# A change to a kernel

A Trainium2 kernel in raw Bass. Each change is traced through the code before it is run; then its result is given, and at the end why.

## The inputs

The reference program's inputs, by name, type and shape:

~~~text
x: float32 [16, 128, 256]
ctx_1024: float32 [16, 128, 256]
g_xattn: float32 [2]
g_ffn: float32 [2]
L0_xattn_Wq: float32 [256, 256]
L0_xattn_bq: float32 [256]
L0_xattn_Wk: float32 [256, 256]
L0_xattn_bk: float32 [256]
L0_xattn_Wv: float32 [256, 256]
L0_xattn_bv: float32 [256]
L0_xattn_Wo: float32 [256, 256]
L0_xattn_bo: float32 [256]
L0_ffn_shared_w1: float32 [512, 256]
L0_ffn_shared_w2: float32 [256, 512]
L0_ffn_expert_w1: float32 [8, 512, 256]
L0_ffn_expert_w2: float32 [8, 256, 512]
L0_ffn_router_w: float32 [8, 256]
L0_ffn_ln_gamma: float32 [256]
L0_ffn_ln_beta: float32 [256]
L1_xattn_gamma_media: float32 [256]
L1_xattn_beta_media: float32 [256]
L1_xattn_gamma_lat: float32 [256]
L1_xattn_beta_lat: float32 [256]
L1_xattn_Wq: float32 [256, 1024]
L1_xattn_bq: float32 [1024]
L1_xattn_Wkv: float32 [256, 2048]
L1_xattn_bkv: float32 [2048]
L1_xattn_Wo: float32 [1024, 256]
L1_xattn_bo: float32 [256]
L1_ffn_proj_w: float32 [8, 256]
L1_ffn_proj_b: float32 [8]
L1_ffn_expert_bias: float32 [8]
L1_ffn_fc1_w: float32 [8, 512, 256]
L1_ffn_fc1_b: float32 [8, 512]
L1_ffn_fc2_w: float32 [8, 256, 512]
L1_ffn_fc2_b: float32 [8, 256]
L1_ffn_sh1_w: float32 [1024, 256]
L1_ffn_sh1_b: float32 [1024]
L1_ffn_sh2_w: float32 [256, 1024]
L1_ffn_sh2_b: float32 [256]
~~~

## The kernel

This version passes the check below. Parts that the changes do not touch are left out, as marked.

~~~python
from contextlib import ExitStack
import concourse.bass as bass
from concourse import mybir
F32 = mybir.dt.float32
F32R = mybir.dt.float32r
BF16 = mybir.dt.bfloat16
I32 = mybir.dt.int32
U32 = mybir.dt.uint32
ALU = mybir.AluOpType
ACT = mybir.ActivationFunctionType
AX = mybir.AxisListType
P = 128
LN_EPS = 1e-5
PARTS3 = ((0, 0), (0, 1), (1, 0))
def at_least(eng, sem, value):
    if isinstance(value, int) and value <= 0:
        return
    eng.wait_ge(sem, value)
# ... lines 19 to 50 left out
        ins = dve.scalar_tensor_tensor(out=v[:, 0:twice], in0=a[:, 0:twice], scalar=LN_EPS, in1=v[:, 0:twice], op0=ALU.mult, op1=ALU.add)
# ... lines 52 to 65 left out
def program(nc, A, out):
    NB, S, D = A["x"].shape
    assert S == P and D == 256
    KD = D // P
    ctx = ExitStack()
    def sb(name, shape, dt=F32, where=ctx, side="left"):
        return where.enter_context(nc.sbuf_tensor(name, shape, dt, side=side))
    def ps(name, shape, dt=F32, where=ctx):
        return where.enter_context(nc.psum_tensor(name, shape, dt))
    def sem(name, where=ctx):
        return where.enter_context(nc.semaphore(name))
    with ctx:
        x_sb = sb("x_sb", [P, NB, D])
# ... lines 79 to 82 left out
        gates = sb("gates", [P, 4])
# ... lines 84 to 88 left out
        g = dict(nc=nc, A=A, sb=sb, ps=ps, sem=sem, NB=NB, D=D, KD=KD, x_sb=x_sb, ctx_sb=ctx_sb, ident=ident,
                 gates=gates, x_mean=x_mean, x_rstd=x_rstd, c_mean=c_mean, c_rstd=c_rstd,
                 x_stats=x_stats, c_stats=c_stats, nt=nt)
        cleared = set()
        with ExitStack() as over, ExitStack() as ahead, ExitStack() as early:
            NE, F, _ = A["L0_ffn_expert_w1"].shape
            KF = F // P
            m0 = dict(w1t=sb("m0_w1t", [P, NE + 1, KD, F], F32R, early), w2t=sb("m0_w2t", [P, NE + 1, KF, D], F32R, early),
# ... lines 97 to 100 left out
                      xg=nc.dram_tensor("m0_sorted", ((NB + NE) * P, D), F32, kind="Internal").ap())
            attention_0(**g, m0=m0, both=(stats[:], mean[:], rstd[:], [t[:] for t in nt2], NB))
            begun = mixture_0(**g, over=over, ahead=ahead, cleared=cleared, m0=m0)
# ... lines 104 to 111 left out
def attention_0(nc, A, sb, ps, sem, NB, D, KD, x_sb, ctx_sb, ident, gates, x_mean, x_rstd, c_mean, c_rstd,
                x_stats, c_stats, nt, m0, both):
    NH = 16
    HD = D // NH
    NG = 4
    NQK, NV = 3, 4
    NE, F = A["L0_ffn_expert_w1"].shape[:2]
    KF = F // P
    NHALF, NRAW = 2 * (NE + 1), 3
    w1t, w2t, s1, s2, ones, zeros, xg = (m0[n] for n in ("w1t", "w2t", "s1", "s2", "ones", "zeros", "xg"))
    with ExitStack() as c:
        W = {n: sb(f"a0_w{n}", [P, KD, D], F32, c) for n in "qkvo"}
        bqk = sb("a0_bqk", [P, 2, KD], F32, c)
        bv, bo = sb("a0_bv", [P, D], F32, c), sb("a0_bo", [P, D], F32, c)
# ... lines 126 to 137 left out
        nmax = sb("a0_nmax", [P, NG, NG], F32, c)
# ... lines 139 to 145 left out
        sums = [sb(f"t_sums{i}", [P, KF], F32, c) for i in range(2)]
# ... lines 147 to 152 left out
        psS = [ps(f"a0_psS{j}", [P, NG, P], F32, c) for j in range(2)]
# ... lines 154 to 166 left out
        def steps(do):
# ... lines 168 to 178 left out
        with nc.Block() as block:
# ... lines 180 to 261 left out
            def _(act):
# ... lines 263 to 287 left out
                def maxima(i):
                    act.wait_ge(s["nmt_done"], i + 1)
                    at_least(act, s["st_done"], 2 * i)
                    act.activation(nmT[:], psX[:, 0, :], ACT.Copy).then_inc(s["nmc_done"], 1)
                def exps(i, ph):
# ... lines 293 to 297 left out
                    ins.then_inc(s["exp_done"], 1)
# ... lines 299 to 306 left out
                def keep(h):
# ... lines 308 to 310 left out
                    act.activation(dst, psQ[:].rearrange("p a m t -> p (a m t)").bitcast(BF16), ACT.Copy).then_inc(s["kept"], 1)
                def keep_scale(h):
                    e = half(h)[0]
                    act.wait_ge(s["spread"], second(h) + 1)
                    act.activation(s2[:, e, :], psX[:, 0:2, :].rearrange("p a t -> p (a t)"), ACT.Copy).then_inc(s["s2_done"], 1)
# ... lines 316 to 334 left out
            def _(dve):
# ... lines 336 to 355 left out
                dve.tensor_copy(sel[:], pick[:, 0, :].unsqueeze(2).to_broadcast([P, NG, P])).then_inc(s["sel_done"], 1)
# ... lines 357 to 360 left out
                dve.tensor_scalar(bo[:], bo[:], gates[:, 0:1], None, ALU.mult).then_inc(s["bo_done"], 1)
                def normed(i):
                    at_least(dve, s["tx_done"], i - 1)
                    dve.tensor_scalar(xn[i % 2][:], x_sb[:, i, :], x_mean[:, i:i + 1], x_rstd[:, i:i + 1],
                                      ALU.subtract, ALU.mult).then_inc(s["xn_done"], 1)
                def values(i):
                    dve.wait_ge(s["v_done"], i + 1)
                    if i == 0:
                        dve.wait_ge(s["zeroed"], 1)
# ... lines 370 to 376 left out
                def maximum(i, ph):
# ... lines 378 to 381 left out
                    ins.then_inc(s["max_done"], 1)
                def split(i):
                    dve.wait_ge(s["max_done"], 2 * i + 2)
                    if i == 0:
                        dve.wait_ge(s["zeroed"], 1)
                    at_least(dve, s["nmt_done"], i)
                    dve.tensor_copy(nmw[:, :, 0:NG], nmax[:]).then_inc(s["nm_hi"], 1)
                    dve.wait_ge(s["nm_hi"], i + 1)
                    dve.tensor_tensor(nmw[:, :, NG:2 * NG], nmax[:], nmw[:, :, 0:NG].bitcast(F32), ALU.subtract).then_inc(s["nm_done"], 1)
                def heads_out(i):
                    dve.wait_ge(s["pv_done"], i + 1)
                    dve.reciprocal(rec[:], psO[:, 1, :, :]).then_inc(s["rec_done"], 1)
# ... lines 394 to 396 left out
                def residual(i):
                    dve.wait_ge(s["y_done"], i + 1)
                    dve.wait_ge(s["resid_done"], i + 1)
                    dve.scalar_tensor_tensor(out=x_sb[:, i, :], in0=psV[:, 1, :], scalar=gates[:, 0:1],
                                             in1=x_sb[:, i, :], op0=ALU.mult, op1=ALU.add).then_inc(s["x_done"], 1)
# ... lines 402 to 404 left out
                def magnitudes(h):
# ... lines 406 to 412 left out
                    dve.tensor_scalar(mag, sums[h % 2][:, 0:rows], 1.0 / width, 1e-5, ALU.mult, ALU.max).then_inc(s["mag_done"], 1)
# ... lines 414 to 458 left out
            def _(pe):
# ... lines 460 to 472 left out
                def value(i):
# ... lines 474 to 480 left out
                    ins.then_inc(s["v_done"], 1)
# ... lines 482 to 525 left out
                def weigh(i):
                    pe.wait_ge(s["exp_done"], 2 * i + 2)
                    pe.wait_ge(s["vs_done"], i + 1)
                    at_least(pe, s["o_done"], i)
                    if i == 0:
                        pe.wait_ge(s["zeroed"], 1)
# ... lines 532 to 600 left out
def mixture_0(nc, A, sb, ps, sem, NB, D, KD, x_sb, ctx_sb, ident, gates, x_mean, x_rstd, c_mean, c_rstd,
# ... lines 602 to 604 left out
    KF = F // P
    NT = NB + NE
# ... lines 607 to 609 left out
    yg = nc.dram_tensor("m0_expert_out", (NT * P, D), F32, kind="Internal").ap()
    n_sb = sb("m0_n", [P, NB, D], F32, over, "right")
    prob = sb("m0_prob", [P, NB], F32, over, "right")
    pos = sb("m0_pos", [P, NB], U32, over, "right")
    NH = A["L1_xattn_bq"].shape[0] // P
    weights = dict(bq=sb("a1_bq", [P, NH], F32, over, "right"), bk=sb("a1_bk", [P, NH], F32, over, "right"),
                   bv=sb("a1_bv", [P, NH], F32, over, "right"), bo=sb("a1_bo", [P, D], F32, over, "right"),
                   gam=sb("a1_gam", [P, 2, D], F32, over, "right"), bet=sb("a1_bet", [P, 2, D], F32, over, "right"))
    with ExitStack() as c:
        owner = sb("m0_owner", [P, NT], I32, c)
# ... lines 620 to 628 stand in the diff
    return dict(n_sb=n_sb, prob=prob, pos=pos, yg=yg, weights=weights, loaded=loaded)
def front_0(nc, sb, ps, sem, NB, NT, D, KD, KF, NE, x_sb, ident, gates, x_stats, x_mean, x_rstd, nt, normed_ahead, n_sb,
            prob, pos, owner, w1t, w2t, s1, s2, gamma, beta, router, ones, upper, xg, scattered, cleared):
    SH, NQ, PAIRS = NE, KF // 2, NB // 2
    SLOTS = 2
    with ExitStack() as c:
        hT = [sb(f"m0_hT{n}", [P, KD, NB, P], F32R, c) for n in ("hi", "lo")]
        g = [sb(f"s0_g{i}", [P, KF, 2 * P], F32, c) for i in range(2)]
        gs = [[sb(f"s0_g{n}{i}", [P, KF, 2 * P], F32R, c) for n in ("hi", "lo")] for i in range(2)]
# ... lines 638 to 640 left out
        logits, shifted, expd, match, hot, rank, tot = (sb(f"r0_{n}", [P, NB, NE], F32, c)
                                                        for n in "logits shifted exp match hot rank tot".split())
        pre = [sb(f"r0_pre{i}", [P, NB, NE], F32, c) for i in range(2)]
        top, which, posf = (sb(f"r0_{n}", [P, NB], F32, c) for n in "top which posf".split())
# ... lines 645 to 649 left out
        after, nown = sb("r0_after", [P, NT, NE], F32, c), sb("r0_nown", [P, NT], F32, c)
        psN = [ps(f"m0_psN{i}", [P, KD, 2, P], F32, c) for i in range(SLOTS)]
        psH = [[ps(f"s0_psH{i}{q}", [P, 2, 2 * P], F32, c) for q in range(NQ)] for i in range(2)]
        psY = [ps(f"s0_psY{i}", [P, 2, D], F32, c) for i in range(2)]
# ... lines 654 to 661 left out
        with nc.Block() as block:
# ... lines 663 to 735 left out
            def _(act):
                def stage_rows(i):
# ... lines 738 to 745 left out
                    act.activation(hT[0][:, :, pair(i), :], h[i % SLOTS][:], ACT.Copy).then_inc(s["h_hi"], 1)
                def silu(i, b, first=False):
# ... lines 748 to 755 left out
                    for q in range(NQ):
# ... lines 757 to 760 left out
                        act.activation(gs[b][0][:, own, :], g[b][:, own, :], ACT.Copy).then_inc(s["g_hi"], 1)
# ... lines 762 to 766 left out
                act.activation(expd[:], shifted[:], ACT.Exp).then_inc(s["exp_done"], 1)
# ... lines 768 to 771 left out
            def _(dve):
                k = Steps(dve, s["steps"])
                late = slice(normed_ahead, NB)
                norms = (x_stats[:, late, :], x_mean[:, late], x_rstd[:, late], [t[:, late] for t in nt], NB - normed_ahead)
                def row(b):
                    dve.tensor_scalar(n_sb[:, b, :], x_sb[:, b, :], x_mean[:, b:b + 1], x_rstd[:, b:b + 1],
                                      ALU.subtract, ALU.mult).then_inc(s["row_done"], 1)
# ... lines 779 to 782 left out
                def rows_in():
                    steps, ahead = norm_length(1), normed_ahead // 2
# ... lines 785 to 793 left out
                def choose():
# ... lines 795 to 802 left out
                    dve.tensor_tensor(shifted[:], logits[:], by_token(top[:]), ALU.subtract).then_inc(s["shifted_done"], 1)
# ... lines 804 to 824 left out
                def probabilities():
                    dve.wait_ge(s["exp_done"], 1)
# ... lines 827 to 829 left out
                def split(i, b, first=False):
                    for q in range(NQ):
                        own = slice(2 * q, 2 * q + 2)
                        dve.wait_ge(s["g_hi"], i * NQ + q + 1)
                        if not first and q == 0:
                            dve.wait_ge(s["down"], (i - 1) * 2)
                        dve.tensor_tensor(gs[b][1][:, own, :], g[b][:, own, :], gs[b][0][:, own, :].bitcast(F32), ALU.subtract)\
                           .then_inc(s["g_lo"], 1)
                def keep(i):
                    dve.wait_ge(s["added"], i)
                    for j in range(2):
                        dve.wait_ge(s["down"], i * 2 + j + 1)
                        dve.tensor_tensor(y[:, j, :], psY[j][:, 0, :], s2g[:], ALU.mult).then_inc(s["kept"], 1)
                    dve.wait_ge(s["kept"], i * 2 + 2)
                    dve.tensor_tensor(x_sb[:, bass.ds(i * 2, 2), :], x_sb[:, bass.ds(i * 2, 2), :], y, ALU.add).then_inc(s["added"], 1)
# ... lines 845 to 852 left out
                dve.tensor_scalar(s2g[:], s2[:, SH, :], gates[:, 2:3], None, ALU.mult).then_inc(s["s2g"], 1)
# ... lines 854 to 856 left out
                for j in range(2):
                    dve.tensor_tensor(y[:, j, :], psY[j][:, 0, :], s2g[:], ALU.mult).then_inc(s["kept"], 1)
                dve.wait_ge(s["kept"], 2)
                dve.tensor_tensor(x_sb[:, 0:2, :], x_sb[:, 0:2, :], y, ALU.add).then_inc(s["added"], 1)
# ... lines 861 to 870 left out
def expert_tiles(nc, sb, ps, sem, NB, NT, D, KD, KF, SH, s2, s1, w1t, w2t, gamma, beta, ident, owner,
                 xg, yg, scattered, A, weights, loaded):
    F = KF * P
    with ExitStack() as c:
# ... lines 875 to 877 left out
        hs = [[sb(f"e0_h{n}{i}", [P, KD, P], F32R, c) for n in ("hi", "lo")] for i in range(2)]
        u = [sb(f"e0_u{i}", [P, F], F32, c) for i in range(2)]
        g = [sb(f"e0_g{i}", [P, KF, P], F32, c) for i in range(2)]
        gs = [[sb(f"e0_g{n}{i}", [P, KF, P], F32R, c) for n in ("hi", "lo")] for i in range(2)]
# ... lines 882 to 885 left out
        psY = [ps(f"e0_psY{i}", [P, D], F32, c) for i in range(2)]
# ... lines 887 to 890 left out
        def steps(step):
# ... lines 892 to 895 left out
        with nc.Block() as block:
            @block.sync
            def _(sp):
# ... lines 899 to 903 left out
                def store(j):
                    sp.wait_ge(s["y_done"], j + 1)
                    sp.dma_start(yg.rearrange("(t p) d -> t p d", p=P)[j], y[j % 2][:]).then_inc(y_out[j % 2], 16)
                def load_weights(n):
                    NI = A["L1_xattn_Wq"].shape[1]
                    if n < 2:
                        own = slice(n * NI, (n + 1) * NI)
                        sp.dma_start(weights["kv"][:, :, own], A["L1_xattn_Wkv"].rearrange("(k p) n -> p k n", p=P)[:, :, own])\
                          .then_inc(loaded["kv"], 16)
                    elif n == 2:
                        sp.dma_start(weights["q"][:], A["L1_xattn_Wq"].rearrange("(k p) n -> p k n", p=P)).then_inc(loaded["q"], 16)
                    else:
                        sp.dma_start(weights["o"][:], A["L1_xattn_Wo"].rearrange("(h p) n -> p h n", p=P)).then_inc(loaded["o"], 16)
                def load_small():
                    NI = A["L1_xattn_Wq"].shape[1]
# ... lines 919 to 941 left out
            def _(pe):
# ... lines 943 to 949 left out
                def up(j):
                    b = j % 2
                    e = pe.value_load(owner[0:1, j:j + 1], min_val=0, max_val=SH - 1)
                    pe.wait_ge(s["split"], j + 1)
# ... lines 954 to 983 left out
            def _(act):
# ... lines 985 to 992 left out
                def up_out(j):
# ... lines 994 to 996 left out
                    act.activation(u[b][:], psH[b][:], ACT.Copy).then_inc(s["up_out"], 1)
# ... lines 998 to 1014 left out
            def _(dve):
                def split(j):
                    b = j % 2
                    dve.wait_ge(s["scaled"], j + 1)
                    at_least(dve, s["up"], j - 1)
                    k = Steps(dve, s["steps"], j)
                    k.step(dve.tensor_copy(hs[b][0][:], h[b][:]))
                    dve.tensor_tensor(hs[b][1][:], h[b][:], hs[b][0][:].bitcast(F32), ALU.subtract).then_inc(s["split"], 1)
                def split2(j):
# ... lines 1024 to 1028 left out
                    dve.tensor_tensor(gs[b][1][:], g[b][:], gs[b][0][:].bitcast(F32), ALU.subtract).then_inc(s["split2"], 1)
                def out(j):
# ... lines 1031 to 1034 left out
                    dve.tensor_tensor(y[b][:], psY[b][:], s2[:, e, :], ALU.mult).then_inc(s["y_done"], 1)
# ... lines 1036 to 1047 left out
def attention_1(nc, A, sb, ps, sem, NB, D, KD, x_sb, ctx_sb, ident, gates, x_mean, x_rstd, c_mean, c_rstd,
                x_stats, c_stats, nt, ahead, cleared, begun, m1, m):
    DH = 128
    NI = A["L1_xattn_Wq"].shape[1]
    NH = NI // DH
    PAIRS = NB // 2
    scale = float(DH) ** -0.5
    with ExitStack() as c:
        wq, wk = ([w[:, n, :].rearrange("p (k n) -> p k n", k=KD) for n in range(2)] for w in (m["w1"], m["w2"]))
        nw = [sb(f"a1_nw{n}", [P, KD, NH, D], F32R, c) for n in ("hi", "lo")]
        bq, bk, bv, bo, gam, bet = (begun["weights"][n] for n in "bq bk bv bo gam bet".split())
        centred = sb("a1_centred", [P, 2, D], F32, c)
# ... lines 1060 to 1066 stand in the diff
            dve.wait_ge(gathered[i], 16)
            dve.scalar_tensor_tensor(out=x_sb[:, i, :], in0=results[:, i, :], scalar=prob[:, i:i + 1],
                                     in1=x_sb[:, i, :], op0=ALU.mult, op1=ALU.add).then_inc(combined, 1)
        def norm(dve, b, n, centre, normed):
            for m_, (src, mean) in enumerate(((ctx_sb, c_mean), (x_sb, x_mean))):
                ins = dve.scalar_tensor_tensor(out=centred[:, m_, :], in0=src[:, b, :], scalar=mean[:, b:b + 1],
                                               in1=gam[:, m_, :], op0=ALU.subtract, op1=ALU.mult)
            ins.then_inc(centre, 1)
            dve.wait_ge(centre, n)
            for m_, rstd in enumerate((c_rstd, x_rstd)):
                ins = dve.scalar_tensor_tensor(out=kv[b % 2][:, m_, :], in0=centred[:, m_, :], scalar=rstd[:, b:b + 1],
                                               in1=bet[:, m_, :], op0=ALU.mult, op1=ALU.add)
            ins.then_inc(normed, 1)
            dve.wait_ge(normed, n)
        with ExitStack() as r:
            rawq, rawkv, rawo = (begun["weights"][n] for n in ("q", "kv", "o"))
# ... lines 1083 to 1091 stand in the diff
            with nc.Block() as block:
                @block.sync
                def _(sp):
                    sp.wait_ge(small_in, 128)
                @block.tensor
                def _(pe):
                    pe.wait_ge(kv_in, 32)
                    for j in range(NH // 2):
                        at_least(pe, s["v_done"], j - 1)
                        for t in range(2):
                            for a in range(KD):
                                cols = slice(NI + (2 * j + t) * DH, NI + (2 * j + t + 1) * DH)
# ... lines 1104 to 1120 stand in the diff
                    act.activation(flat(wq[0]), flat(rawq[:]), ACT.Copy, scale=scale).then_inc(s["q_hi"], 1)
                    act.wait_ge(kv_in, 32)
                    act.activation(wk[0], rawkv[:, :, 0:NI], ACT.Copy).then_inc(s["k_hi"], 1)
# ... lines 1124 to 1144 stand in the diff
                                             op0=ALU.mult, op1=ALU.subtract)
                    dve.wait_ge(s["k_hi"], 1)
                    dve.tensor_tensor(wk[1], rawkv[:, :, 0:NI], wk[0].bitcast(F32), ALU.subtract)
                    for i in range(READY):
                        combine(dve, i, s["combined"])
                    for i in range(READY):
                        dve.wait_ge(s["combined"], i + 1)
                        ins = dve.bn_stats(x_stats[:, i, :], x_sb[:, i, :])
                    ins.then_inc(s["stats_done"], 1)
                    dve.wait_ge(s["stats_done"], 1)
                    ready = (x_stats[:, 0:READY, :], x_mean[:, 0:READY], x_rstd[:, 0:READY], [t[:, 0:READY] for t in nt], 0)
                    for n in range(norm_length(0)):
                        k.step(norm_step(dve, n, *ready))
# ... lines 1158 to 1183 stand in the diff
        psU = [ps(f"a1_psU{i}", [P, KD, 2 * P], F32, c) for i in range(2)]
# ... lines 1185 to 1192 stand in the diff
        NORM_AT, TURN_AT, TOKENS_AT = {0: 0, 2: 1}, {3: 0, 5: 1}, {4: 0, 6: 1}
        def coming(n, table):
            h, pair = n % NH, n // NH + 1
            return 2 * pair + table[h] if h in table and n < NU and pair < PAIRS else None
        def turned_before(n):
            return 2 + sum(coming(m, TURN_AT) is not None for m in range(min(n, NU)))
        with nc.Block() as block:
            @block.sync
            def _(sp):
                with nc.allow_non_contiguous_dma(reason="a few hundred small parameters"):
                    for dst, src in ((m["b1"][:], A["L1_ffn_sh1_b"].rearrange("(k p) -> p k", p=P)),
                                     (m["b2s"][:], A["L1_ffn_sh2_b"].partition_broadcast(P)),
                                     (m["proj"][:], A["proj_T"].rearrange("(k p) e -> p k e", p=P)),
                                     (m["pb"][:], A["L1_ffn_proj_b"].partition_broadcast(P)),
                                     (m["eb"][:], A["L1_ffn_expert_bias"].partition_broadcast(P))):
                        sp.dma_start(dst, src).then_inc(s["m1_in"], 16)
                RT = 2 * NB // NE
# ... lines 1210 to 1217 stand in the diff
                sp.wait_ge(s["zeroed"], NE * 16)
                sp.wait_ge(s["m1_in"], 80)
            @block.tensor
            def _(pe):
                def turn_kv(b, probs_turned):
                    at_least(pe, s["normed"], b - 1)
                    at_least(pe, s["kv_lo"], b)
                    at_least(pe, s["pt_lo"], probs_turned)
                    for a in range(KD):
                        for m in range(2):
                            ins = pe.transpose(psT[:, a, m, :], kv[b % 2][:, m, a * P:(a + 1) * P], ident[:])
# ... lines 1229 to 1263 left out
                def weigh(ch):
                    gr, b = divmod(ch, 2)
                    pair = gr // (NH // 2)
                    pe.wait_ge(s["pt_lo"], 2 * gr + 2)
                    pe.wait_ge(s["tok_lo"], 2 * pair + b + 1)
                    at_least(pe, s["u_lo"], ch - 1)
                    for f in range(KD):
                        for m, (kt, (x, y)) in enumerate([(kt, xy) for kt in range(2) for xy in PARTS3]):
                            ins = pe.matmul(psU[b][:, f, :], tok[pair % 2][x][:, b, kt, f * P:(f + 1) * P],
                                            pT[gr % 2][y][:, b, kt, :, :].rearrange("p h t -> p (h t)"),
                                            start=(m == 0), stop=(m == 5))
                    ins.then_inc(s["u_done"], 1)
                def output(ch):
                    gr, b = divmod(ch, 2)
                    pair, j = divmod(gr, NH // 2)
# ... lines 1279 to 1284 stand in the diff
                                first = j == 0 and b == 0 and hh == 0 and f == 0 and (x, y) == PARTS3[0]
                                last = j == NH // 2 - 1 and hh == 1 and f == KD - 1 and (x, y) == PARTS3[2]
# ... lines 1287 to 1301 stand in the diff
                        output(n - LAG_Y)
                    if 0 <= n - LAG_U < NCH:
                        weigh(n - LAG_U)
                    if 0 <= n - LAG_T < NU:
                        turn(n - LAG_T, turned_before(n + 1))
            @block.scalar
            def _(act):
                def stage_kv(b):
                    pair, bb = divmod(b, 2)
                    act.wait_ge(s["kv_turned"], b + 1)
                    at_least(act, s["q_done"], (pair - 1) * NH)
                    act.activation(kvT[pair % 2][0][:, :, bb, :, :].rearrange("p a m t -> p a (m t)"),
                                   psT[:].rearrange("p a m t -> p a (m t)"), ACT.Copy).then_inc(s["kv_hi"], 1)
                def stage_tokens(b):
                    pair, bb = divmod(b, 2)
                    at_least(act, s["normed"], b - 1)
                    at_least(act, s["u_done"], (pair - 1) * NH)
                    act.activation(tok[pair % 2][0][:, bb, :, :], kv[b % 2][:], ACT.Copy).then_inc(s["tok_hi"], 1)
                def keys(n):
                    act.wait_ge(s["k_done"], n + 1)
                    at_least(act, s["s_done"], n - 1)
                    act.activation(k_[n % 2][0][:], psK[:], ACT.Identity, bias=bk[:, n % NH:n % NH + 1]).then_inc(s["k_hi"], 1)
                def queries(n):
                    act.wait_ge(s["q_done"], n + 1)
                    act.activation(q[n % 2][0][:], psQ[:], ACT.Identity, bias=bq[:, n % NH:n % NH + 1]).then_inc(s["q_hi"], 1)
                def exps(n):
# ... lines 1328 to 1335 stand in the diff
                    at_least(act, s["u_done"], 2 * gr - 2)
                    act.activation(pT[gr % 2][0][:, :, :, hh, :], psT[:], ACT.Copy).then_inc(s["pt_hi"], 1)
                def weigh(ch):
                    act.wait_ge(s["u_done"], ch + 1)
                    at_least(act, s["y_done"], ch - 1)
                    act.activation(u[ch % 2][0][:], psU[ch % 2][:], ACT.Copy).then_inc(s["u_hi"], 1)
                def round_weights(w):
# ... lines 1343 to 1357 stand in the diff
                        stage_kv(coming(n, TURN_AT))
                    if 0 <= n - LAG_U < NCH:
                        weigh(n - LAG_U)
                    if 0 <= n - LAG_T < NU:
                        turn(n - LAG_T)
                    if 0 <= n - NU - 1 < 2:
                        round_weights(n - NU - 1)
            @block.gpsimd
            def _(pool):
                recycle(nc, pool, cleared)
                pool.memset(m["ones"][:], 1.0).then_inc(s["m1_const"], 1)
                pool.wait_ge(s["m1_const"], 1)
# ... lines 1370 to 1382 stand in the diff
                    dve.wait_ge(s["kv_turned"], b - 1)
                    dve.wait_ge(s["tok_lo"], b - 1)
                    if b >= READY:
                        dve.wait_ge(s["links"], norm_length(0) * (1 if b < SOON else 2))
                    norm(dve, b, b - 1, s["centred"], s["normed"])
                def stage_kv(b):
# ... lines 1389 to 1391 left out
                    dve.tensor_tensor(lanes(kvT[pair % 2][1][:, :, bb, :, :]), lanes(psT[:]),
                                      lanes(kvT[pair % 2][0][:, :, bb, :, :]).bitcast(F32), ALU.subtract).then_inc(s["kv_lo"], 1)
                def keys(n):
                    dve.wait_ge(s["k_hi"], n + 1)
                    dve.scalar_tensor_tensor(out=k_[n % 2][1][:], in0=psK[:], scalar=bk[:, n % NH:n % NH + 1],
                                             in1=k_[n % 2][0][:].bitcast(F32), op0=ALU.add, op1=ALU.subtract).then_inc(s["k_lo"], 1)
                def queries(n):
                    dve.wait_ge(s["q_hi"], n + 1)
                    dve.scalar_tensor_tensor(out=q[n % 2][1][:], in0=psQ[:], scalar=bq[:, n % NH:n % NH + 1],
# ... lines 1401 to 1413 stand in the diff
                    dve.wait_ge(s["pt_hi"], n + 1)
                    dve.tensor_tensor(pT[gr % 2][1][:, :, :, hh, :], psT[:], pT[gr % 2][0][:, :, :, hh, :].bitcast(F32),
                                      ALU.subtract).then_inc(s["pt_lo"], 1)
                def weigh(ch):
                    dve.wait_ge(s["u_hi"], ch + 1)
                    dve.tensor_tensor(u[ch % 2][1][:], psU[ch % 2][:], u[ch % 2][0][:].bitcast(F32), ALU.subtract).then_inc(s["u_lo"], 1)
                def residual(pair):
                    dve.wait_ge(s["y_done"], (pair + 1) * NH)
                    dve.wait_ge(s["resid"], 2 * pair + 2)
                    own = x_sb[:, 2 * pair:2 * pair + 2, :]
                    dve.scalar_tensor_tensor(out=own, in0=psY[:], scalar=gates[:, 1:2], in1=own,
                                             op0=ALU.mult, op1=ALU.add).then_inc(s["x_done"], 1)
                def statistics(pair):
                    dve.wait_ge(s["x_done"], pair + 1)
                    for b in (2 * pair, 2 * pair + 1):
                        ins = dve.bn_stats(x_stats[:, b, :], x_sb[:, b, :])
                    ins.then_inc(s["stats_done"], 1)
                def lower_weights(w):
# ... lines 1432 to 1438 stand in the diff
                    dve.bn_stats(x_stats[:, b, :], x_sb[:, b, :]).then_inc(s["entered"], 1)
                def entry_link(part, n):
                    own, done = (slice(READY, SOON), SOON - READY) if part == 0 else (slice(SOON, NB), NB - READY)
                    if n == 0:
                        dve.wait_ge(s["entered"], done)
                    at_least(dve, s["links"], part * norm_length(0) + n)
                    norm_step(dve, n, x_stats[:, own, :], x_mean[:, own], x_rstd[:, own], [t[:, own] for t in nt], 0).then_inc(s["links"], 1)
                DONE = NB - 2
                before = (x_stats[:, 0:DONE, :], x_mean[:, 0:DONE], x_rstd[:, 0:DONE], [t[:, 0:DONE] for t in nt], 0)
                def chain(n):
                    if n == 0:
                        dve.wait_ge(s["stats_done"], PAIRS - 1)
                    else:
                        dve.wait_ge(s["chain"], n)
                    norm_step(dve, n, *before).then_inc(s["chain"], 1)
# ... lines 1454 to 1468 stand in the diff
                        stage_kv(coming(n, TURN_AT))
                    if 0 <= n - LAG_S < NU:
                        normalize(n - LAG_S)
                    if 0 <= n - LAG_U < NCH:
                        weigh(n - LAG_U)
                    if 0 <= n - LAG_T < NU:
                        turn(n - LAG_T)
                    if n >= NH + LAG_Y - 1 and (n - LAG_Y + 1) % NH == 0:
                        residual((n - LAG_Y + 1) // NH - 1)
                        statistics((n - LAG_Y + 1) // NH - 1)
                    if 1 <= n < 1 + SOON - READY:
                        enter(READY + n - 1)
                    elif SOON <= n < NB:
# ... lines 1482 to 1494 left out
                dve.wait_ge(s["m1_in"], 80)
                dve.tensor_scalar(m["b2s"][:], m["b2s"][:], gates[:, 3:4], None, ALU.mult)
def sorted_tokens(nc, A, NB, D):
    NE = A["fc1_T"].shape[0]
    NTOK = NB * P
    CAP = -(-(-(-NTOK * 2 // NE) * 5) // 4)
    return dict(NE=NE, CAP=CAP, xr=nc.dram_tensor("m1_tokens", (NTOK, D), F32, kind="Internal").ap(),
                yg=nc.dram_tensor("m1_results", (2 * NTOK + NE * CAP, D), F32, kind="Internal").ap())
def feed_forward_1(nc, A, sb, ps, sem, NB, D, KD, x_sb, ident, gates, x_stats, x_mean, x_rstd, nt, m1, m, out):
    NE, CAP, xr, yg = (m1[n] for n in ("NE", "CAP", "xr", "yg"))
    F, KS = A["fc1_T"].shape[2], A["sh1_T"].shape[1] // P
    NTOK, NSLOT = NB * P, NE * CAP
    PAIRS, NQ, KF, NT, HALF = NB // 2, KS // 2, F // P, CAP // P, CAP // 2
    NC, NG, NY = 2 * KF, 4, 4
    assert CAP % P == 0 and HALF <= 512 and KD * F == KF * D and NQ == NG
    rows_sb, b2s, ones, upper, b1, proj, pb, eb = (m[n] for n in ("rows", "b2s", "ones", "upper", "b1", "proj", "pb", "eb"))
    with ExitStack() as c:
# ... lines 1512 to 1553 left out
        psY = [ps(f"f1_psY{i}", [P, 2, D], F32, c) for i in range(2)]
# ... lines 1555 to 1563 left out
        which, ordered = sb("r1_which", [P, 2, NB], F32, c), sb("r1_ordered", [P, 2, NB], F32, c)
# ... lines 1565 to 1580 left out
        LAST, SLOTS = NB - 2, 3
        BESIDE = (6, 9, 12)
        banks = (psX[0][:, 0:D], psX[1][:, 0:D], psY[1][:, 0, :])
        psN = lambda i: banks[i % SLOTS].rearrange("p (a t) -> p a t", a=KD)
# ... lines 1585 to 1615 left out
        with nc.Block() as block:
            @block.sync
            def _(sp):
# ... lines 1619 to 1652 left out
                for j in range(GROUPS):
                    own = slice(j * PG, (j + 1) * PG)
                    sp.wait_ge(s["combined"], NB + (j + 1) * PG)
                    sp.dma_start(out[own].rearrange("b p d -> p b d"), x_sb[:, own, :]).then_inc(s["out_done"], 16)
# ... lines 1657 to 1772 left out
            def _(act):
                def gelu(i, q):
# ... lines 1775 to 1782 left out
                    act.activation(gs[i % 2][0][:, 2 * q:2 * q + 2, :], g[q % 2], ACT.Copy).then_inc(s["g_hi"], 1)
                def w1_hi(e):
                    act.wait_ge(w1_in[e % 2], e // 2 * 16 + 16)
                    at_least(act, s["xup"], (e - 1) * NC)
                    act.activation(xw1[e % 2][0], flat(raw1[e % 2]), ACT.Copy).then_inc(s["w1_hi"], 1)
                def w2_hi(e):
                    act.wait_ge(w2_in[e % 2], e // 2 * 16 + 16)
                    at_least(act, s["xdown"], (e - 1) * NT)
                    act.activation(xw2[e % 2][0], flat(raw2[e % 2]), ACT.Copy).then_inc(s["w2_hi"], 1)
                def turn(e, t):
# ... lines 1793 to 1795 left out
                    act.activation(xT[e % 2][0][:, :, t * P:(t + 1) * P], psX[n % 2][:, 0:KD * P].rearrange("p (a t) -> p a t", a=KD),
                                   ACT.Copy).then_inc(s["xt_hi"], 1)
                def xgelu(e, k):
# ... lines 1799 to 1801 left out
                    act.activation(xg_[n % NG], psH[k % NG][:, 0:HALF], ACT.Gelu, bias=xb1[:, e, f:f + 1]).then_inc(s["xgelu"], 1)
# ... lines 1803 to 1846 left out
            def _(pool):
                def gather(e, t):
                    if t == 0:
                        at_least(pool, s["turned"], (e - 1) * NT)
                    pool.indirect_dma_start(xin[e % 2][:, t, :], None, xr, bass.IndirectOffsetOnAxis(ap=comes[:, e * NT + t:e * NT + t + 1], axis=0))\
                        .then_inc(x_in[e % 2][t], 16)
# ... lines 1853 to 1881 left out
            def _(dve):
                k = Steps(dve, s["steps"])
                def split(i, q):
                    dve.wait_ge(s["g_hi"], i * NQ + q + 1)
                    dve.tensor_tensor(gs[i % 2][1][:, 2 * q:2 * q + 2, :], g[q % 2], gs[i % 2][0][:, 2 * q:2 * q + 2, :].bitcast(F32),
                                      ALU.subtract).then_inc(s["g_lo"], 1)
# ... lines 1888 to 1897 left out
                def rows_in():
                    steps = norm_length(0)
# ... lines 1900 to 2073 left out
                def bias(i):
# ... lines 2075 to 2142 left out
    A = {k[3:]: nc.dram_tensor(k, v.shape, mybir.dt.from_np(v.dtype), kind="ExternalInput").ap() for k, v in arrays.items()}
# ... lines 2144 to 2146 left out
~~~

## The check

Each version is built for the chip and then run in the instruction-level simulator with its race detector on. The run must end, and the outputs must be finite and agree with the reference within bounds. A version can fail by a data race, a semaphore race, a deadlock, NaN or inf, wrong values, a read of memory that it has not written, or a refusal by the build. The simulator fills memory that was never written with NaN and refuses most reads of bytes that still belong to an earlier tile.

## Change 1, to the kernel above

~~~diff
--- before.py
+++ after.py
@@ -620,9 +620,9 @@
         scattered = [sem(f"m0_scattered{i}") for i in range(2)]
         front_0(nc, sb, ps, sem, NB, NT, D, KD, KF, NE, x_sb, ident, gates, x_stats, x_mean, x_rstd, nt, NB - 3, n_sb,
                 prob, pos, owner, w1t, w2t, s1, s2, gamma, beta, router, ones, upper, xg, scattered, cleared)
+        weights.update(o=sb("a1_rawo", [P, A["L1_xattn_Wo"].shape[0] // P, D], F32, over, "right"))
         weights.update(q=sb("a1_rawq", [P, KD, A["L1_xattn_Wq"].shape[1]], F32, ahead, "right"),
-                       kv=sb("a1_rawkv", [P, KD, A["L1_xattn_Wkv"].shape[1]], F32, ahead, "right"),
-                       o=sb("a1_rawo", [P, A["L1_xattn_Wo"].shape[0] // P, D], F32, ahead, "right"))
+                       kv=sb("a1_rawkv", [P, KD, A["L1_xattn_Wkv"].shape[1]], F32, ahead, "right"))
         loaded = {n: sem(f"a1w_{n}_in", ahead) for n in ("q", "kv", "o", "small")}
         expert_tiles(nc, sb, ps, sem, NB, NT, D, KD, KF, SH, s2, s1, w1t, w2t, gamma, beta, ident, owner,
                      xg, yg, scattered, A, weights, loaded)
@@ -1060,7 +1060,7 @@
         kv = [sb(f"a1_kv{i}", [P, 2, D], F32, c) for i in range(2)]
         results, prob, pos, made = (begun[n] for n in ("n_sb", "prob", "pos", "yg"))
         gathered = [sem(f"e0_gathered{i}") for i in range(NB)]
-        READY = 4
+        READY, SOON = 4, 8
         def gather(pool, i):
             pool.indirect_dma_start(results[:, i, :], None, made, bass.IndirectOffsetOnAxis(ap=pos[:, i:i + 1], axis=0)).then_inc(gathered[i], 16)
         def combine(dve, i, combined):
@@ -1083,9 +1083,7 @@
             vT = sb("a1_vT", [P, NH, D], F32, r)
             bvw = sb("a1_bvw", [P, NH, P], F32, r)
             psW = [ps(f"a1_psW{i}", [P, 2, D], F32, r) for i in range(2)]
-            psN = [ps(f"a1_psN{i}", [P, KD, D], F32, r) for i in range(3)]
-            psB = ps("a1_psB", [P, D], F32, r)
-            names = "q_hi k_hi steps combined stats_done bv_wide v_turned v_done n_done n_hi n_lo b_done b_sum centred normed".split()
+            names = "q_hi k_hi steps combined stats_done v_turned v_done centred normed".split()
             s = {n: sem(f"a1w_{n}", r) for n in names}
             q_in, kv_in, o_in, small_in = (begun["loaded"][n] for n in ("q", "kv", "o", "small"))
             flat = lambda t: t.rearrange("p a n -> p (a n)")
@@ -1104,17 +1102,6 @@
                                 ins = pe.transpose(psW[j % 2][:, t, a * P:(a + 1) * P], rawkv[:, a, cols], ident[:])
                         ins.then_inc(s["v_turned"], 1)
                     pe.wait_ge(o_in, 16)
-                    for h in range(NH):
-                        if h % 2 == 0:
-                            pe.wait_ge(s["v_done"], h // 2 + 1)
-                        at_least(pe, s["n_lo"], h - 2)
-                        for a in range(KD):
-                            ins = pe.matmul(psN[h % 3][:, a, :], vT[:, h, a * P:(a + 1) * P], rawo[:, h, :], start=True, stop=True)
-                        ins.then_inc(s["n_done"], 1)
-                    pe.wait_ge(s["bv_wide"], 1)
-                    for h in range(NH):
-                        ins = pe.matmul(psB[:], bvw[:, h, :], rawo[:, h, :], start=(h == 0), stop=(h == NH - 1))
-                    ins.then_inc(s["b_done"], 1)
                 @block.scalar
                 def _(act):
                     act.wait_ge(q_in, 16)
@@ -1124,21 +1111,12 @@
                     for j in range(NH // 2):
                         act.wait_ge(s["v_turned"], j + 1)
                         act.activation(vT[:, 2 * j:2 * j + 2, :], psW[j % 2][:], ACT.Copy).then_inc(s["v_done"], 1)
-                    for h in range(NH):
-                        act.wait_ge(s["n_done"], h + 1)
-                        act.activation(nw[0][:, :, h, :], psN[h % 3][:], ACT.Copy).then_inc(s["n_hi"], 1)
                 @block.gpsimd
                 def _(pool):
-                    for i in range(NB):
+                    for i in range(SOON):
                         gather(pool, i)
-                    pool.wait_ge(small_in, 128)
-                    pool.tensor_copy(bvw[:], bv[:].unsqueeze(2).to_broadcast([P, NH, P])).then_inc(s["bv_wide"], 1)
                 @block.vector
                 def _(dve):
-                    def product(h):
-                        dve.wait_ge(s["n_hi"], h + 1)
-                        dve.tensor_tensor(nw[1][:, :, h, :], psN[h % 3][:], nw[0][:, :, h, :].bitcast(F32), ALU.subtract)\
-                           .then_inc(s["n_lo"], 1)
                     k = Steps(dve, s["steps"])
                     dve.wait_ge(s["q_hi"], 1)
                     dve.scalar_tensor_tensor(out=flat(wq[1]), in0=flat(rawq[:]), scalar=scale, in1=flat(wq[0]).bitcast(F32),
@@ -1158,26 +1136,22 @@
                     dve.wait_ge(small_in, 128)
                     for b in range(2):
                         norm(dve, b, b + 1, s["centred"], s["normed"])
-                    for h in range(NH):
-                        product(h)
                     dve.tensor_scalar(bq[:], bq[:], scale, None, ALU.mult)
-                    dve.wait_ge(s["b_done"], 1)
-                    dve.tensor_tensor(bo[:], psB[:], bo[:], ALU.add).then_inc(s["b_sum"], 1)
-                    dve.wait_ge(s["b_sum"], 1)
-                    dve.tensor_scalar(bo[:], bo[:], gates[:, 1:2], None, ALU.mult)
         ahead.close()
         raw = [results[:].rearrange("p b d -> p (b d)")[:, n * KD * NI:(n + 1) * KD * NI] for n in range(2)]
         NE, yg = m1["NE"], m1["yg"]
-        zeros = sb("a1_zeros", [P, D], F32, c)
-        tok = [[sb(f"a1_tok{n}{i}", [P, 2, 2, D], F32R, c) for n in ("hi", "lo")] for i in range(2)]
-        kvT = [[sb(f"a1_kvT{n}{i}", [P, KD, 2, 2, P], F32R, c) for n in ("hi", "lo")] for i in range(2)]
+        tok = [[sb(f"a1_tok{n}{i}", [P, 2, 2, D], F32R, c) for n in ("hi", "lo")] for i in (1, 0)][::-1]
+        kvT = [[sb(f"a1_kvT{n}{i}", [P, KD, 2, 2, P], F32R, c) for n in ("hi", "lo")] for i in (1, 0)][::-1]
+        zeros = sb("a1_zeros", [P, D // 2], F32, c)
         q = [[sb(f"a1_q{n}{i}", [P, 2, P], F32R, c) for n in ("hi", "lo")] for i in range(2)]
         k_ = [[sb(f"a1_k{n}{i}", [P, 2, 2 * P], F32R, c) for n in ("hi", "lo")] for i in range(2)]
         probs = [sb(f"a1_probs{i}", [P, 2, 2 * P], F32, c) for i in range(2)]
         pT = [[sb(f"a1_pT{n}{i}", [P, 2, 2, 2, P], F32R, c) for n in ("hi", "lo")] for i in range(2)]
         u = [[sb(f"a1_u{n}{i}", [P, KD, 2 * P], F32R, c) for n in ("hi", "lo")] for i in range(2)]
         NU = PAIRS * NH
-        nmax, sums, rsum = (sb(f"a1_{n}", [P, NU, 2], F32, c) for n in ("nmax", "sums", "rsum"))
+        NM = 2
+        softmax = sb("a1_softmax", [P, 3, NM, 2], F32, c)
+        nmax, sums, rsum = (softmax[:, n] for n in range(3))
         psK, psQ = ps("a1_psK", [P, 2, 2 * P], F32, c), ps("a1_psQ", [P, 2, P], F32, c)
         psS = [ps(f"a1_psS{i}", [P, 2, 2 * P], F32, c) for i in range(2)]
         psT = ps("a1_psT", [P, 2, 2, P], F32, c)
@@ -1185,8 +1159,12 @@
         psY = ps("a1_psY", [P, 2, D], F32, c)
         names = ("centred normed resid kv_turned kv_hi kv_lo tok_hi tok_lo k_done k_hi k_lo q_done q_hi q_lo s_done max_done "
                  "exp_done rsum_done p_done t_done pt_hi pt_lo u_done u_hi u_lo y_done x_done const_done zeroed w1_in w2_in w_hi "
-                 "m1_in m1_const stats_done chain combined entered links").split()
+                 "m1_in m1_const stats_done chain combined entered links bv_wide n_done n_hi n_lo b_done b_sum").split()
         s = {n: sem(f"a1_{n}", c) for n in names}
+        psN = [t[:] for t in psU] + [psY[:]]
+        psB = psY[:, 0, :]
+        PER_UNIT = 2
+        rawo = begun["weights"]["o"]
         LAG_S, LAG_T, LAG_U, LAG_Y = 1, 2, 4, 5
         NCH = NU
         UNITS = NU + LAG_Y
@@ -1210,8 +1188,8 @@
                 sp.wait_ge(s["const_done"], 1)
                 for e in range(NE):
                     sp.wait_ge(s["k_done"], e * NU // NE + 1)
-                    sp.dma_start(yg[e * RT * P:(e + 1) * RT * P].rearrange("(t p) d -> p t d", p=P),
-                                 zeros[:].unsqueeze(1).to_broadcast([P, RT, D])).then_inc(s["zeroed"], 16)
+                    sp.dma_start(yg[e * RT * P:(e + 1) * RT * P].rearrange("(p t) (n d) -> p (t n) d", p=P, n=2),
+                                 zeros[:].unsqueeze(1).to_broadcast([P, 2 * RT, D // 2])).then_inc(s["zeroed"], 16)
                 sp.wait_ge(s["combined"], NB - READY)
                 sp.dma_start(raw[0].rearrange("p (k f) -> p k f", k=KD), A["sh1_T"].rearrange("(k p) f -> p k f", p=P)).then_inc(s["w1_in"], 16)
                 sp.dma_start(raw[1].rearrange("p (k d) -> p k d", d=D), A["sh2_T"].rearrange("(k p) d -> p k d", p=P)).then_inc(s["w2_in"], 16)
@@ -1279,6 +1257,8 @@
                     pe.wait_ge(s["u_lo"], ch + 1)
                     if j == 0 and b == 0:
                         at_least(pe, s["x_done"], pair)
+                    if ch == 0:
+                        pe.wait_ge(s["b_sum"], 1)
                     for hh in range(2):
                         for f in range(KD):
                             for x, y in PARTS3:
@@ -1287,15 +1267,33 @@
                                 ins = pe.matmul(psY[:, b, :], u[ch % 2][x][:, f, hh * P:(hh + 1) * P], nw[y][:, f, 2 * j + hh, :],
                                                 start=first, stop=last, skip_group_check=True)
                     ins.then_inc(s["y_done"], 1)
+                def product(h):
+                    at_least(pe, s["n_lo"], h - 2)
+                    for a in range(KD):
+                        ins = pe.matmul(psN[h % 3][:, a, :], vT[:, h, a * P:(a + 1) * P], rawo[:, h, :], start=True, stop=True)
+                    ins.then_inc(s["n_done"], 1)
+                def values_bias():
+                    pe.wait_ge(s["bv_wide"], 1)
+                    pe.wait_ge(s["n_lo"], NH - 2)
+                    for h in range(NH):
+                        ins = pe.matmul(psB, bvw[:, h, :], rawo[:, h, :], start=(h == 0), stop=(h == NH - 1))
+                    ins.then_inc(s["b_done"], 1)
                 turn_kv(0, 0)
                 turn_kv(1, 0)
                 for n in range(UNITS):
                     if n < NU:
                         keys(n)
+                    if n * PER_UNIT < NH:
+                        product(n * PER_UNIT)
                     if 0 <= n - LAG_S < NU:
                         score(n - LAG_S)
                     if n < NU:
                         queries(n)
+                    if n * PER_UNIT < NH:
+                        product(n * PER_UNIT + 1)
+                    if n * PER_UNIT == NH:
+                        values_bias()
+                        pe.wait_ge(s["n_lo"], NH)
                     if coming(n, TURN_AT) is not None:
                         turn_kv(coming(n, TURN_AT), n - LAG_T)
                     if 0 <= n - LAG_Y < NCH:
@@ -1328,8 +1326,8 @@
                     act.wait_ge(s["max_done"], n + 1)
                     at_least(act, s["t_done"], n - 1)
                     for b in range(2):
-                        act.activation(probs[n % 2][:, b, :], psS[n % 2][:, b, :], ACT.Exp, bias=nmax[:, n, b:b + 1],
-                                       accum_out=sums[:, n, b:b + 1]).then_inc(s["exp_done"], 1)
+                        act.activation(probs[n % 2][:, b, :], psS[n % 2][:, b, :], ACT.Exp, bias=nmax[:, n % NM, b:b + 1],
+                                       accum_out=sums[:, n % NM, b:b + 1]).then_inc(s["exp_done"], 1)
                 def turn(n):
                     gr, hh = divmod(n, 2)
                     act.wait_ge(s["t_done"], n + 1)
@@ -1343,15 +1341,22 @@
                     act.wait_ge(s["w1_in" if w == 0 else "w2_in"], 16)
                     act.wait_ge(s["q_done"], NU)
                     act.activation(m["w1" if w == 0 else "w2"][:, 0, :], raw[w], ACT.Copy).then_inc(s["w_hi"], 1)
+                def product(h):
+                    act.wait_ge(s["n_done"], h + 1)
+                    act.activation(nw[0][:, :, h, :], psN[h % 3], ACT.Copy).then_inc(s["n_hi"], 1)
                 for b in range(2):
                     stage_kv(b)
                     stage_tokens(b)
                 for n in range(UNITS):
                     if n < NU:
                         keys(n)
+                        if n * PER_UNIT < NH:
+                            product(n * PER_UNIT)
                         queries(n)
                     if 0 <= n - LAG_S < NU:
                         exps(n - LAG_S)
+                    if n * PER_UNIT < NH:
+                        product(n * PER_UNIT + 1)
                     if coming(n, TOKENS_AT) is not None:
                         stage_tokens(coming(n, TOKENS_AT))
                     if coming(n, TURN_AT) is not None:
@@ -1370,13 +1375,22 @@
                 pool.affine_select(out=m["upper"][:], in_=m["ones"][:], compare_op=ALU.is_gt, fill=0.0, base=0,
                                    pattern=[[1, P]], channel_multiplier=-1).then_inc(s["m1_const"], 1)
                 pool.memset(zeros[:], 0.0).then_inc(s["const_done"], 1)
-                for b in range(NB):
+                pool.tensor_copy(bvw[:], bv[:].unsqueeze(2).to_broadcast([P, NH, P])).then_inc(s["bv_wide"], 1)
+                def lower_tokens(b):
                     pair, bb = divmod(b, 2)
-                    at_least(pool, s["normed"], b - 1)
-                    pool.tensor_tensor(x_sb[:, b, :], x_sb[:, b, :], bo[:], ALU.add).then_inc(s["resid"], 1)
                     pool.wait_ge(s["tok_hi"], b + 1)
                     pool.tensor_tensor(tok[pair % 2][1][:, bb, :, :], kv[b % 2][:], tok[pair % 2][0][:, bb, :, :].bitcast(F32),
                                        ALU.subtract).then_inc(s["tok_lo"], 1)
+                lower_tokens(0)
+                lower_tokens(1)
+                for i in range(SOON, NB):
+                    gather(pool, i)
+                pool.wait_ge(s["b_sum"], 2)
+                for b in range(NB):
+                    at_least(pool, s["normed"], b - 1)
+                    pool.tensor_tensor(x_sb[:, b, :], x_sb[:, b, :], bo[:], ALU.add).then_inc(s["resid"], 1)
+                    if b >= 2:
+                        lower_tokens(b)
             @block.vector
             def _(dve):
                 def later_norm(b):
@@ -1401,13 +1415,13 @@
                                              in1=q[n % 2][0][:].bitcast(F32), op0=ALU.add, op1=ALU.subtract).then_inc(s["q_lo"], 1)
                 def maximum(n):
                     dve.wait_ge(s["s_done"], n + 1)
-                    dve.tensor_reduce(nmax[:, n, :], psS[n % 2][:], AX.X, ALU.max, negate=True).then_inc(s["max_done"], 1)
+                    dve.tensor_reduce(nmax[:, n % NM, :], psS[n % 2][:], AX.X, ALU.max, negate=True).then_inc(s["max_done"], 1)
                 def normalize(n):
                     dve.wait_ge(s["exp_done"], 2 * n + 2)
-                    dve.reciprocal(rsum[:, n, :], sums[:, n, :]).then_inc(s["rsum_done"], 1)
+                    dve.reciprocal(rsum[:, n % NM, :], sums[:, n % NM, :]).then_inc(s["rsum_done"], 1)
                     dve.wait_ge(s["rsum_done"], n + 1)
                     for b in range(2):
-                        ins = dve.tensor_scalar(probs[n % 2][:, b, :], probs[n % 2][:, b, :], rsum[:, n, b:b + 1], None, ALU.mult)
+                        ins = dve.tensor_scalar(probs[n % 2][:, b, :], probs[n % 2][:, b, :], rsum[:, n % NM, b:b + 1], None, ALU.mult)
                     ins.then_inc(s["p_done"], 1)
                 def turn(n):
                     gr, hh = divmod(n, 2)
@@ -1432,7 +1446,6 @@
                     dve.wait_ge(s["w_hi"], w + 1)
                     own = m["w1" if w == 0 else "w2"]
                     dve.tensor_tensor(own[:, 1, :], raw[w], own[:, 0, :].bitcast(F32), ALU.subtract)
-                SOON = 8
                 def enter(b):
                     combine(dve, b, s["combined"])
                     dve.wait_ge(s["combined"], b - READY + 1)
@@ -1454,15 +1467,30 @@
                 def row(b):
                     dve.wait_ge(s["chain"], norm_length(0))
                     dve.tensor_scalar(m["rows"][:, b, 0:D], x_sb[:, b, :], x_mean[:, b:b + 1], x_rstd[:, b:b + 1], ALU.subtract, ALU.mult)
+                def product(h):
+                    dve.wait_ge(s["n_hi"], h + 1)
+                    dve.tensor_tensor(nw[1][:, :, h, :], psN[h % 3], nw[0][:, :, h, :].bitcast(F32), ALU.subtract)\
+                       .then_inc(s["n_lo"], 1)
+                def sum_bias():
+                    dve.wait_ge(s["b_done"], 1)
+                    dve.tensor_tensor(bo[:], psB, bo[:], ALU.add).then_inc(s["b_sum"], 1)
+                    dve.wait_ge(s["b_sum"], 1)
+                    dve.tensor_scalar(bo[:], bo[:], gates[:, 1:2], None, ALU.mult).then_inc(s["b_sum"], 1)
                 stage_kv(0)
                 stage_kv(1)
                 for n in range(UNITS):
                     if n < NU:
                         keys(n)
+                    if n * PER_UNIT < NH:
+                        product(n * PER_UNIT)
                     if 0 <= n - LAG_S < NU:
                         maximum(n - LAG_S)
                     if n < NU:
                         queries(n)
+                    if n * PER_UNIT < NH:
+                        product(n * PER_UNIT + 1)
+                    if n * PER_UNIT == NH:
+                        sum_bias()
                     if coming(n, NORM_AT) is not None:
                         later_norm(coming(n, NORM_AT))
                     if coming(n, TURN_AT) is not None:
~~~

### Trace

**Step 1. Inventory.**
- mixture_0: `a1_rawo` moves from `ahead` to `over`, right side, before q and kv.
- `SOON = 8` is hoisted.
- First block of attention_1: the psN and psB tensors, the product and bias matmuls, their drains, the `bvw` copy and gathers 8..NB-1 leave.
- Allocations: `tok` and `kvT` come first after `r` closes, built for i in (1, 0) and reversed; `zeros` is halved; `softmax` has NM=2 slots.
- Semaphores: six names join the second set. psN becomes psU0, psU1, psY, and psB becomes half of psY.
- The zeroing DMA is reshaped.
- PE, Act and DVE gain `product`; PE gains `values_bias`, DVE `sum_bias`. Pool gains the `bvw` copy, late gathers and a wait on `b_sum`.

**Step 2. Sizes.** D=256 and KD=2. `assert ... NQ == NG` with NG=4 and `NQ = KS//2` gives KS=8. `raw[1]` has KD*NI elements viewed with d=D for sh2_T of KS blocks, so KD*NI = KS*D, NI=1024 and NH=8. Both raw slices need 4096 elements of `results`, so NB is at least 16.

**Step 3. PSUM reuse by products.** psU is [P,2,256] fp32, 2048 B, one bank; psY is the same. `psN[h % 3]` therefore has the right shape. PE product(3) needs n_lo ≥ 1, so slot 0 was drained by DVE; product(7) needs n_lo ≥ 5, so product 4 is drained. At n=4, `values_bias` waits n_lo ≥ 6, which covers product 5, the last user of psY. Then `pe.wait_ge(s["n_lo"], NH)` frees psU before weigh(0), also n=4. Output(0) at n=5 waits `b_sum` ≥ 1, after DVE has read psB. Act reads, then DVE reads after n_hi, so those two do not collide.

**Step 4. Progress.** At n=0 PE runs keys, product 0, queries, product 1. Act runs keys(0), product(0), queries(0), product(1); DVE runs keys, product 0, queries, product 1. The orders agree. At n=3 products 6 and 7 follow the same order. `sum_bias` at n=4 waits b_done, which PE issues before weigh. Pool waits `b_sum` 2 and only then lowers token 2, whose first reader is weigh for pair 1, at chunk 8. later_norm(2) needs tok_lo 1 and later_norm(3) needs 2, both supplied before Pool's wait. No cycle shows.

**Step 5. `b_sum` counts.** DVE increments once, waits for 1, then increments again. PE waits 1 and Pool waits 2, both from the same engine in order. Pool's reads of `bo` follow the scaled write.

**Step 6. Softmax slots.** Does maximum(n) overwrite nmax while exps(n-2) reads it? DVE ran normalize(n-1), behind `dve.wait_ge(s["exp_done"], 2 * n + 2)`, earlier in its loop, so exps(n-2) is finished. exps(n) writing sums waits t_done ≥ n-1, which follows p_done of n-2. For rsum, turn(n-2) at iteration n has waited pt_hi n-1, after the scaling of n-2. All three slots close.

**Step 7. Zeroing DMA.** Per expert RT*P rows of 256 are viewed as 128 partitions by 2*RT by 128, and the source is 2*RT by 128. Element counts agree, and all values are zero.

**Step 8. Late gathers.** Gathers 8..NB-1 now go out in the second block. enter(8) comes in through `dve.wait_ge(gathered[i], 16)`. `raw` loads over results wait for `combined` ≥ NB-READY, so every gather has landed and been consumed.

**Step 9. Lifetimes of `vT` and `bvw`.** Both are still opened on `r`:
`vT = sb("a1_vT", [P, NH, D], F32, r)` and `bvw = sb("a1_bvw", [P, NH, P], F32, r)`.
The second block lies after `with ExitStack() as r` ends, yet it uses both. Which tensors take their bytes? Let B be the left-side base after `kv` in `c`. vT takes 8*256*4 = 8192 B, so [B, B+8192). bvw takes 8*128*4 = 4096 B, so [B+8192, B+12288).

After `r` closes, the first left allocations are the tok ones. Each is 2*2*256*4 = 4096 B. The outer loop runs 1 then 0:
- tok hi1 [B, B+4096)
- tok lo1 [B+4096, B+8192)
- tok hi0 [B+8192, B+12288)
- tok lo0 [B+12288, B+16384)
- kvT1 starts at B+16384.

`[::-1]` reverses only the list, not the addresses. `ahead.close()` frees the right side and does not move B.

**Step 10. vT under tok1.** The first writer of tok hi1 is Act's stage_tokens(2), where `TOKENS_AT = {4: 0, 6: 1}` gives n=4. Act has by then passed product(7), which waits n_done 8, so every matmul reading vT is complete. Pool writes tok lo1 after tok_hi 3. This overlay is ordered.

**Step 11. bvw under tok hi0.** bvw occupies exactly tok[0][0]. Pool writes it with
`pool.tensor_copy(bvw[:], bv[:].unsqueeze(2)...)`, after its own constants. Act writes the same bytes with stage_tokens(0) and (1) before the loop:
`act.activation(tok[pair % 2][0][:, bb, :, :], kv[b % 2][:], ACT.Copy)`.
Its guards are `at_least(act, s["normed"], b - 1)` and `u_done` with -8, both no-ops, plus kv_turned from stage_kv. None carries Pool's `bv_wide`; the printed waits on bv_wide are PE's only. Pool in turn waits for no Act increment before the copy. So the two writes are unordered.

Further, PE reads bvw in values_bias at n=4 after `bv_wide` 1, when Act has normally put the tokens there. Whichever write lands second destroys the other: either the bias product uses token values, or weigh(0) uses bias values as tokens. Keys and scores use kvT, so they neither order nor hide this.

**Step 12. Space.** rawo stays live through the second block: +8192 B, minus 512 for zeros and about 1.5 KiB for the statistics. The full total cannot be formed, since the sizes in `m` are left out. The right-side order (over, then ahead) remains last-in first-out.

**Step 13. Weighing.** PSUM reuse, semaphore counts, slots and vT all close. The bvw overlay does not: Pool's write and Act's write of B+8192..B+12288 have no ordering on any schedule, and the race detector should meet them at the start of the second block. Wrong values would only follow behind that. A refusal for space is possible but unsupported. The forecast is a data race on SBUF.

Verdict before the run: it fails with a data race (chance of passing: 10 in 100).

### Result

The version failed with a data race.

~~~text
RaceCondition: Single-core race (core 0)
WRITE(a1_tokhi0) without proper synchronization with prior op WRITE(a1_bvw) which is Pool instruction #137, but this WRITE is only synchronized with Pool instructions through #133.
Prior Instruction I-13484 :  PL TensorCopy out=[dt.float32@a1_bvw_set:[[1024, 128], [1, 1024]]] in=[dt.float32@a1_bv_set:[[8, 128], [1, 8], [0, 128]]]  update:S[a1_bv_wide]++1
Current Instruction I-12420 : ACT Activation out=[dt.float32r@a1_tokhi0_set:[[1024, 128], [1, 512]]] in=[dt.float32@a1_kv0_set:[[512, 128], [1, 512]], 0, 1, 0] func=ActivationFunctionType.Copy  update:S[a1_tok_hi]++1
~~~

## Trying a fix

Step 11 found this: Pool's `a1_bvw` copy, instruction #137, and Act's write of `a1_tokhi0` share bytes, while Act is synchronized with Pool only through #133. A repair must place `bvw` under a tile first written after `b_done`; only `tok` lo1 qualifies, behind Pool's wait for `b_sum` 2.

~~~diff
--- before.py
+++ after.py
@@ -1141,6 +1141,8 @@
         raw = [results[:].rearrange("p b d -> p (b d)")[:, n * KD * NI:(n + 1) * KD * NI] for n in range(2)]
         NE, yg = m1["NE"], m1["yg"]
-        tok = [[sb(f"a1_tok{n}{i}", [P, 2, 2, D], F32R, c) for n in ("hi", "lo")] for i in (1, 0)][::-1]
-        kvT = [[sb(f"a1_kvT{n}{i}", [P, KD, 2, 2, P], F32R, c) for n in ("hi", "lo")] for i in (1, 0)][::-1]
+        tok, kvT = [None, None], [None, None]
+        for i in (1, 0):
+            kvT[i] = [sb(f"a1_kvT{n}{i}", [P, KD, 2, 2, P], F32R, c) for n in ("hi", "lo")]
+            tok[i] = [sb(f"a1_tok{n}{i}", [P, 2, 2, D], F32R, c) for n in ("lo", "hi")][::-1]
         zeros = sb("a1_zeros", [P, D // 2], F32, c)
         q = [[sb(f"a1_q{n}{i}", [P, 2, P], F32R, c) for n in ("hi", "lo")] for i in range(2)]
~~~

The 8192 bytes of `vT` now lie under kvT hi1 and lo1, first written at n=3 after Act and DVE have passed product(7). `bvw` lies under tok lo1, first written by `lower_tokens(2)` after `b_sum` 2, hence after PE's last read. Tiles keep their sizes, so the space total is unchanged, and list indices stay the same. The remaining risk is a second fault that the early race hid, in left-out lines or in the moved products. A pass is likely. Chance of passing: 80 in 100.

The patched version passed the check.

The pass confirms the new byte order in the simulator; the patched version was not run on a chip. It cures the fault, adds no wait and gives up nothing of the change. In the cause, "only `tok` lo1 qualifies" is false: `u` hi0 and lo0, 2048 B each and so together the size of `bvw`, are first written by weigh(0) on Act behind `u_done` 1 and on DVE behind `u_hi` 1, which also comes after `b_done`. Nor "must" it be an overlay: bytes of its own for `bvw`, space permitting, would also separate the writes.

## Why change 1 failed

The deciding rule comes from the stack: bytes of a closed `r` pass to the next left-side allocations, so the first writer of each new tile on them has to come after the old buffer's last write and last read, or the old buffer's first write after the new tile's last use. In the passing kernel every use of `bvw` lay in the first block, before `tok` existed.

A chip is harmed too (not run). The Trainium skill's overview calls unsynced concurrent access a real hazard.

The trace in hindsight. Step 9 decided it by laying `tok` over the closed `r` allocations, and step 11 found no wait between the two writes. The message confirms rows of 1024 elements per partition for both tensors, hence NH = 8. The `u_done` guard is indeed -8, and chunk 8 is the first of pair 1. The patched version settles step 12's open question of space and supports the closures in steps 3 to 8 in the simulator. Step 10's ordering of `vT` held for `tok` 1; in the patched version `vT` lies under kvT 1 instead. That the full space total could not be formed rested on left-out lines.

To carry over. When work moves past the close of the stack that owns its buffers, lay the later allocations over them in bytes, and require the uses of the two to be ordered apart: the first writer of the overlay after the old buffer's last write and last read, or the old buffer's first write after the overlay's last use.
